# A change to a kernel

A Trainium2 kernel in raw Bass. Each change is traced through the code before it is run; then its result is given, and at the end why.

## The inputs

The reference program's inputs, by name, type and shape:

~~~text
L0_attn_x: float32 [4, 512, 128]
L0_attn_Wq: float32 [128, 128]
L0_attn_Wk: float32 [128, 128]
L0_attn_Wv: float32 [128, 128]
L0_attn_Wg: float32 [128, 128]
L0_attn_Wgk1: float32 [128, 16]
L0_attn_Wgk2: float32 [16, 128]
L0_attn_bgk2: float32 [128]
L0_attn_gamma: float32 [128]
L0_attn_beta: float32 [128]
L0_attn_Wout: float32 [128, 128]
L0_ffn_w1_w: float32 [512, 128]
L0_ffn_w1_s: float32 [512]
L0_ffn_w2_w: float32 [512, 128]
L0_ffn_w2_s: float32 [512]
L0_ffn_h1_w: float32 [512, 512]
L0_ffn_h1_s: float32 [512]
L0_ffn_h2_w: float32 [512, 512]
L0_ffn_h2_s: float32 [512]
L0_ffn_w3_w: float32 [128, 512]
L0_ffn_w3_s: float32 [128]
~~~

## The kernel

This version passes the check below. Parts that the changes do not touch are left out, as marked.

~~~python
from contextlib import ExitStack
import concourse.bass as bass
from concourse import mybir
P = 128
F32 = mybir.dt.float32
F32R = mybir.dt.float32r
ALU = mybir.AluOpType
ACT = mybir.ActivationFunctionType
EPS = 1e-5
GATE_SCALE = 1.0 / 16.0
SILU_SET, GELU_SET = "silu_and_others", "gelu_and_others"
def gla_ffn_kernel(nc, x, xT0, proj, gk1T, gk2, bias, cols, Wout, w12T, hT, w3T, w3s, out):
    B, L, HID = x.shape
    RANK = gk1T.shape[0]
    D_HID = w12T.shape[2]
    HEADS = 16
    DH = HID // HEADS
    TILES = L // P
    OB = D_HID // P
    HALF = P // 2
    assert HID == P and L == 512 and DH == 8 and OB == 4
    with ExitStack() as ctx:
        def sb(name, shape, dt=F32):
            return ctx.enter_context(nc.sbuf_tensor(name, shape, dt))
        def sem(name):
            return ctx.enter_context(nc.semaphore(name))
        def arena(name, nbytes, *tensors):
            base = -(-nc.sbuf_base // 32) * 32
            slab = sb(name, [P, nbytes // 4])
            return [nc.alloc_sbuf_tensor_at(n, shape, dt, offset=base + off) for n, shape, dt, off in tensors]
        ROW = L * 4
# ... lines 32 to 53 left out
        VECS = 4 * OB + 3
# ... lines 55 to 75 left out
        q_swap = nc.dram_tensor("q_swap", [2, B - 1, HALF, L], F32).ap()
# ... lines 77 to 95 left out
        SLOTS = 3
# ... lines 97 to 102 left out
        e_var = sb("e_var", [P, TILES])
        e_rstd = sb("e_rstd", [P, TILES])
        A = [ctx.enter_context(nc.psum_tensor(f"att{i}", [P, L], F32)) for i in range(4)]
        F = [ctx.enter_context(nc.psum_tensor(f"ffn{i}", [P, L], F32)) for i in range(4)]
# ... lines 107 to 199 left out
        e_mv_ready = sem("e_mv_ready")
        e_var_ready = sem("e_var_ready")
        e_rstd_ready = sem("e_rstd_ready")
        e_minus_ready = sem("e_minus_ready")
        e_shift_ready = sem("e_shift_ready")
        w3_tok_loaded = sem("w3_tok_loaded")
        w3_scaled = sem("w3_scaled")
# ... lines 207 to 214 left out
        def tile(j):
            return slice(j * P, (j + 1) * P)
        def flat(t):
            return t.rearrange("p a d -> p (a d)")
# ... lines 219 to 224 left out
        WG = len(weight_groups)
        ALL_BLOCKS = [(layer, o) for layer in range(3) for o in range(OB)]
        ON_POOL = [(0, 0), (0, 1), (0, 2), (1, 0), (1, 1)]
        ON_DVE = [(0, 3), (1, 2), (1, 3), (2, 1), (2, 0), (2, 2), (2, 3)]
        hidden = ((f1_hi, f1_lo), (f2_hi, f2_lo), (f1_hi, f1_lo))
        LAYER_2_BANK = (0, 2, 3, 1)
        def rested(b, layer, o):
            side, order = (pool_rested, ON_POOL) if (layer, o) in ON_POOL else (dve_rested, ON_DVE)
            return side, len(order) * b + order.index((layer, o)) + 1
        def out_bank(layer, o):
            return F[((2 * o + 1) % 4, o, LAYER_2_BANK[o])[layer]]
        def full_block(layer, o):
            if (layer, o) not in ON_POOL:
                return out_bank(layer, o)[:]
            return full[:, o % SLOTS]
        W3_BANK, Y_BANK = F[2], A[0]
        def q_bank(b, k):
            first_row = isinstance(b, int) and b == 0
            return A[k % 2 if first_row else 1 - k % 2]
        LAST_HID = (A[2], A[3], A[1], A[0])
        X_BANK = (None, F[0], F[1], F[2])
        Z_BANK = (A[3], F[3], F[0], F[1])
        KV_BANKS = ((A[1], A[2]), (F[3], F[2]), (F[3], F[2]), (F[3], F[2]))
        Q_BANK = (A[0], F[0], F[0], A[1])
        G_BANK = (F[1], F[0], F[2], F[3])
# ... lines 250 to 275 left out
            def store_out(b):
                sp.wait_ge(out_ready, TILES * (b + 1) + 1)
                sp.dma_start(out_rows[b], out_tok[:, b]).then_inc(out_stored, 16)
# ... lines 279 to 292 left out
        def _(pool):
# ... lines 294 to 301 left out
            rep_v = rep_f[:].rearrange("p k (h v) -> p k h v", v=DH)
            nc.gpsimd.affine_select(out=rep_v, in_=rep_v, compare_op=ALU.not_equal, fill=1.0, base=0,
                                    pattern=[[-1, DH // 2], [-(DH // 2), HEADS], [0, DH]],
                                    channel_multiplier=1).then_inc(rep_half, 1)
            pool.wait_ge(rep_half, 1)
            nc.gpsimd.affine_select(out=rep_v, in_=rep_v, compare_op=ALU.not_equal, fill=1.0, base=-HALF,
                                    pattern=[[-1, DH // 2], [-(DH // 2), HEADS], [0, DH]],
                                    channel_multiplier=1).then_inc(consts_ready, 1)
            nc.gpsimd.memset(half_neg[:], -0.5).then_inc(consts_ready, 1)
            nc.gpsimd.memset(eps[:], EPS).then_inc(consts_ready, 1)
            nc.gpsimd.memset(ones[:], 1.0).then_inc(consts_ready, 1)
            pool.wait_ge(consts_zero, 3)
            nc.gpsimd.affine_select(out=center[:], in_=center[:], compare_op=ALU.not_equal, fill=1.0 - 1.0 / P, base=0,
                                    pattern=[[-1, P]], channel_multiplier=1).then_inc(consts_ready, 1)
            pool.wait_ge(consts_ready, 6)
            def outer_products(b, tiles):
                for j in tiles:
                    if j == 0:
                        if not (isinstance(b, int) and b == 0):
                            pool.wait_ge(uT_ready, DH * b)
                    pool.wait_ge(kv_copied, 2 * b + j // 2 + 1)
                    k_b = kv_tok[:, b, j, 0:HID].rearrange("p (h k) -> p k h", k=DH)
                    v_b = kv_tok[:, b, j, HID:2 * HID].rearrange("p (h v) -> p h v", v=DH)
                    nc.gpsimd.tensor_tensor(
                        u_tok[:, j].rearrange("p k (h v) -> p k h v", v=DH),
                        v_b.unsqueeze(1).to_broadcast([P, DH, HEADS, DH]),
                        k_b.unsqueeze(3).to_broadcast([P, DH, HEADS, DH]), ALU.mult).then_inc(u_ready, 1)
            def sum_over_k(b, ks):
                for k in ks:
                    pool.wait_ge(y_ready, DH * b + k + 1)
                    if k == 1:
                        if not (isinstance(b, int) and b == 0):
                            pool.wait_ge(oT_ready, b)
                        first = y[:, 0]
                    else:
                        pool.wait_ge(summed, (DH - 3) * b + k - 1)
                        first = o_acc[:]
                    nc.gpsimd.tensor_tensor(o_acc[:], first, y[:, k % 4], ALU.add).then_inc(summed, 1)
            def rstd_of(b, var, var_ready, rstd, rstd_ready):
                pool.wait_ge(var_ready, b + 1)
                nc.gpsimd.tensor_tensor(rstd[:], var[:], half_neg[:], ALU.pow).then_inc(rstd_ready, 1)
            def o_rstd_of(b):
                rstd_of(b, o_var, o_var_ready, o_rstd, o_rstd_ready)
            def r_rstd_of(b):
                rstd_of(b, r_var, r_var_ready, r_rstd, r_rstd_ready)
            def e_rstd_of(b):
                pool.wait_ge(out_ready, TILES * b + 1)
                rstd_of(b, e_var, e_var_ready, e_rstd, e_rstd_ready)
                pool.wait_ge(e_rstd_ready, b + 1)
                pool.wait_ge(e_minus_ready, b + 1)
                nc.gpsimd.tensor_tensor(e_shift[:], e_minus[:], e_rstd[:], ALU.mult).then_inc(e_shift_ready, 1)
            def rest(b, layer, o):
                if layer == 0:
                    pool.wait_ge(f1_hi_ready, OB * b + o + 1)
                    pool.wait_ge(f1_ready, OB * b + o + 1)
                else:
                    pool.wait_ge(gelu_ready, 2 * OB * b + OB * (layer - 1) + o + 1)
                hi, lo = hidden[layer]
                nc.gpsimd.tensor_tensor(lo[:, o], full_block(layer, o), hi[:, o].bitcast(F32),
                                        ALU.subtract).then_inc(pool_rested, 1)
            def weight_lo(n):
                raw, hi, lo, (raw_loaded, hi_loaded) = weight_groups[n]
                pool.wait_ge(raw_loaded, 16)
                pool.wait_ge(hi_loaded, 16)
                nc.gpsimd.tensor_tensor(lo, raw, hi.bitcast(F32), ALU.subtract).then_inc(wT_lo_ready, 1)
            def first_layer(b, follows):
                rest(b, 0, 0)
                rest(b, 0, 1)
                rest(b, 0, 2)
                if follows:
                    sum_over_k(b + 1, (1, 2))
            def attention_end(a, tiles, last_tiles):
                o_rstd_of(a)
                if a >= 2:
                    e_rstd_of(a - 2)
                outer_products(a + 1, tiles)
                r_rstd_of(a)
                outer_products(a + 1, last_tiles)
            def ffn_middle(b, follows):
                sum_over_k(b + 1, range(3, DH - 2))
                rest(b, 1, 0)
                rest(b, 1, 1)
                if follows:
                    outer_products(b + 2, (0, 1))
            pool.dma_start(w12_hi[:], w12T).then_inc(w12_hi_loaded, 16)
            pool.dma_start(h_hi[:, 0], hT[:, 0]).then_inc(h1_hi_loaded, 16)
            pool.dma_start(h_hi[:, 1], hT[:, 1]).then_inc(h2_hi_loaded, 16)
            pool.dma_start(w3_hi[:], w3T).then_inc(w3_hi_loaded, 16)
            weight_lo(0)
            weight_lo(1)
            sum_over_k(0, (1,))
            weight_lo(2)
            sum_over_k(0, (2,))
            weight_lo(3)
            sum_over_k(0, (3, 4, 5))
            weight_lo(4)
            weight_lo(5)
            pool.wait_ge(o_ready, 1)
            outer_products(1, (0,))
            attention_end(0, (1, 2), (3,))
            first_layer(0, True)
            ffn_middle(0, True)
            attention_end(1, (2,), (3,))
            first_layer(1, True)
            ffn_middle(1, True)
            attention_end(2, (2,), (3,))
            first_layer(2, True)
            ffn_middle(2, False)
            attention_end(B - 1, (), ())
            first_layer(B - 1, False)
            pool.wait_ge(w3_tok_loaded, 32)
            nc.gpsimd.tensor_tensor(w3_tok[:], w3_tok[:], w3_row[:].unsqueeze(1).to_broadcast([P, OB, HID]),
                                    ALU.mult).then_inc(w3_scaled, 1)
            e_rstd_of(B - 2)
            for j in range(TILES):
                col = slice(j, j + 1)
                pool.wait_ge(e_var_ready, B + j)
                nc.gpsimd.tensor_tensor(e_rstd[:, col], e_var[:, col], half_neg[:, col],
                                        ALU.pow).then_inc(e_rstd_ready, 1)
                if j < TILES - 1:
                    pool.wait_ge(e_rstd_ready, B + j)
                    pool.wait_ge(e_minus_ready, B + j)
                    pool.wait_ge(out_ready, TILES * (B - 1) + 1)
                    nc.gpsimd.tensor_tensor(e_shift[:, col], e_minus[:, col], e_rstd[:, col],
                                            ALU.mult).then_inc(e_shift_ready, 1)
        @block.tensor
        def _(pe):
            def three_passes(ps, wh, wl, mh, ml, start=True, stop=True, before_lo=None):
                nc.tensor.matmul(ps, wh, mh, start=start, stop=False)
                nc.tensor.matmul(ps, wl, mh, start=False, stop=False)
                if before_lo is not None:
                    pe.wait_ge(*before_lo)
                return nc.tensor.matmul(ps, wh, ml, start=False, stop=stop)
            def transpose_x(b):
                pe.wait_ge(x_loaded[b], 16)
                for j in range(TILES):
                    last = nc.tensor.transpose(X_BANK[b][:, tile(j)], x_tok[:, b, j, :], ident[:])
                last.then_inc(xT_ready, 1)
            def project_kv(b):
                if b == 0:
                    pe.wait_ge(x_hi_ready, 1)
                    pe.wait_ge(x_lo_ready, 1)
                    pe.wait_ge(proj_lo_ready, 1)
                kv_h = proj_hi[:, 0:2, :].rearrange("p n c -> p (n c)")
                kv_l = proj_lo[:, 0:2, :].rearrange("p n c -> p (n c)")
                for pair in range(2):
                    if b == 1:
                        pe.wait_ge(*((z_log_ready, 2), (x_lo_ready, 4))[pair])
                    elif b >= 2:
                        pe.wait_ge(kv_copied, 2 * (b - 1) + pair + 1)
                    for half in range(2):
                        t = tile(2 * pair + half)
# ... lines 454 to 458 left out
            def project(b, n, bank, ready):
                three_passes(bank[:], proj_hi[:, n], proj_lo[:, n], x_hi[:, b], x_lo[:, b]).then_inc(ready, 1)
# ... lines 461 to 471 left out
            def project_q(b):
                pe.wait_ge(proj_lo_ready, 3)
                if b >= 1:
                    pe.wait_ge(*((z_log_ready, 3), (q_lo_ready, 2), (y_ready, DH))[b - 1])
                project(b, 2, Q_BANK[b], q_ready)
            def project_g(b):
                pe.wait_ge(*((z_log_ready, 4), (q_lo_ready, 3), (kv_copied, 2 * B), (kv_copied, 2 * B - 1))[b])
                project(b, 3, G_BANK[b], g_ready)
            def replicate_q(b, k):
                if k == 0:
                    if isinstance(b, int) and b == 0:
                        pe.wait_ge(q_lo_ready, 1)
                    else:
                        pe.wait_ge(x2_lo_ready, b)
                        for stacked in (q_stacked[0:1] if isinstance(b, int) else q_stacked[1:]):
                            pe.wait_ge(stacked, 32)
                elif k == 1:
                    if isinstance(b, int) and b == 0:
                        pe.wait_ge(kv_copied, 1)
                    else:
                        pe.wait_ge(x2_ready, TILES * b)
                        pe.wait_ge(e_sum_ready, b)
                else:
                    pe.wait_ge(y_ready, DH * b + k - 1)
                half, n = k // (DH // 2), k % (DH // 2)
                if isinstance(b, int) and b == 0:
                    part = slice(half * HALF, (half + 1) * HALF)
                    nc.tensor.matmul(q_bank(b, k)[:], rep[part, n], q_hi[part, b], start=True, stop=False)
                    nc.tensor.matmul(q_bank(b, k)[:], rep[part, n], q_lo[part, b], start=False,
                                     stop=True).then_inc(q_rep_ready, 1)
                else:
                    nc.tensor.matmul(q_bank(b, k)[:], rep[:, n], (q_hi, q_lo)[half][:, b], start=True,
                                     stop=True).then_inc(q_rep_ready, 1)
            def transpose_u(b, k):
                if k == 0:
                    pe.wait_ge(u_ready, TILES * (b + 1))
                    if not (isinstance(b, int) and b == 0):
                        pe.wait_ge(o_stats_ready, TILES * b)
                elif k == 1:
                    if isinstance(b, int) and b == 0:
                        pe.wait_ge(z_log_ready, 1)
                    else:
                        pe.wait_ge(gated, b)
                else:
                    pe.wait_ge(scanned, DH * b + k - 1)
                for j in range(TILES):
                    last = nc.tensor.transpose(A[2 + k % 2][:, tile(j)], u_tok[:, j, k], ident[:])
                last.then_inc(uT_ready, 1)
            def transpose_o(b):
                pe.wait_ge(o_ready, b + 1)
                for j in range(TILES):
                    last = nc.tensor.transpose(A[2][:, tile(j)], o_acc[:, tile(j)], ident[:])
                last.then_inc(oT_ready, 1)
            def center_o(b):
                pe.wait_ge(o_ready, b + 1)
                nc.tensor.matmul(A[3][:], center[:], o_acc[:], start=True, stop=True).then_inc(centered, 1)
            def project_beta(b):
                pe.wait_ge(silu_g_ready, b + 1)
                pe.wait_ge(wout_beta_ready, 1)
                for j in range(TILES):
                    last = nc.tensor.matmul(G_BANK[b][:, tile(j)], silu_g[:, b, tile(j)], wout_beta[:],
                                            start=True, stop=True)
                last.then_inc(beta_part_ready, 1)
            def project_out(b):
                pe.wait_ge(gated, b + 1)
                for j in range(TILES):
                    last = nc.tensor.matmul(A[0][:, tile(j)], og[:, tile(j)], wout[:], start=True, stop=True)
                last.then_inc(r_ready, 1)
            def transpose_x2(b):
                for j in range(TILES):
                    pe.wait_ge(x2_ready, TILES * b + j + 1)
                    last = nc.tensor.transpose(A[1][:, tile(j)], x2[:, j], ident[:])
                last.then_inc(x2T_ready, 1)
            def bank_read(b, layer, o):
                if layer == 0:
                    pe.wait_ge(f1_ready, OB * b + o + 1)
                else:
                    pe.wait_ge(gelu_ready, 2 * OB * b + OB * (layer - 1) + o + 1)
                if (layer, o) not in ON_POOL:
                    pe.wait_ge(*rested(b, layer, o))
            def ffn_in(b, o, with_lo):
                if o == 0:
                    pe.wait_ge(x2_hi_ready, b + 1)
                    if isinstance(b, int) and b == 0:
                        pe.wait_ge(beta_part_added, 2)
                if o == 1 and isinstance(b, int) and b == 0:
                    pe.wait_ge(beta_part_added, B)
                if o == 1:
                    pe.wait_ge(yT_ready, b + 1)
                if o >= 2:
                    pe.wait_ge(silu_a_ready, OB * b + o - 1)
                for n, ready in ((0, a_ready), (1, b_ready)):
                    bank = F[(2 * o + n) % 4]
                    if n == 1 and o >= 2:
                        bank_read(b, 0, o - 2)
                    nc.tensor.matmul(bank[:], w12_hi[:, n, tile(o)], x2_hi[:], start=True, stop=False)
                    if with_lo:
                        nc.tensor.matmul(bank[:], w12_lo[:, n, tile(o)], x2_hi[:], start=False, stop=False)
                    if o == 0 and n == 0:
                        pe.wait_ge(x2_lo_ready, b + 1)
                    nc.tensor.matmul(bank[:], w12_hi[:, n, tile(o)], x2_lo[:], start=False,
                                     stop=True).then_inc(ready, 1)
            def ffn_hidden(b, layer, o, with_lo):
                src_hi = hidden[layer - 1][0]
                bank = out_bank(layer, o)
                if layer == 1 and o in (0, 2):
                    pe.wait_ge(silu_a_ready, OB * b + OB - 1 + o // 2)
                elif layer == 1:
                    bank_read(b, 0, OB - 2 + o // 2)
                else:
                    bank_read(b, 1, LAYER_2_BANK[o])
                for c in range(OB):
                    if layer == 1:
                        pe.wait_ge(f1_hi_ready, OB * b + c + 1)
                    else:
                        pe.wait_ge(gelu_hi_ready, 2 * OB * b + c + 1)
                    nc.tensor.matmul(bank[:], h_hi[:, layer - 1, c, tile(o)], src_hi[:, c],
                                     start=(c == 0), stop=False)
                    if with_lo:
                        nc.tensor.matmul(bank[:], h_lo[:, layer - 1, c, tile(o)], src_hi[:, c],
                                         start=False, stop=False)
            def ffn_hidden_rest(b, layer, o):
                for c in range(OB):
                    pe.wait_ge(*rested(b, layer - 1, c))
                    last = nc.tensor.matmul(out_bank(layer, o)[:], h_hi[:, layer - 1, c, tile(o)],
                                            hidden[layer - 1][1][:, c], start=False, stop=(c == OB - 1))
                last.then_inc(hid_ready, 1)
            def ffn_out_hi(b, with_lo):
                bank_read(b, 2, 1)
                for c in range(OB):
                    pe.wait_ge(gelu_hi_ready, 2 * OB * b + OB + c + 1)
                    nc.tensor.matmul(W3_BANK[:], w3_hi[:, c], f1_hi[:, c], start=(c == 0), stop=False)
                    if with_lo:
                        nc.tensor.matmul(W3_BANK[:], w3_lo[:, c], f1_hi[:, c], start=False, stop=False)
            def ffn_out_rest(b):
                for c in range(OB):
                    pe.wait_ge(*rested(b, 2, c))
                    last = nc.tensor.matmul(W3_BANK[:], w3_hi[:, c], f1_lo[:, c], start=False, stop=(c == OB - 1))
                last.then_inc(w3_ready, 1)
            def last_hidden_1(with_lo):
                b = B - 1
                pe.wait_ge(o_stats_ready, TILES * B)
                pe.wait_ge(gated, B)
                pe.wait_ge(x2_lo_ready, B)
                pe.wait_ge(e_sum_ready, B)
                def hi(c, o):
                    nc.tensor.matmul(LAST_HID[o][:], h_hi[:, 0, c, tile(o)], f1_hi[:, c], start=(c == 0), stop=False)
                    if with_lo:
                        nc.tensor.matmul(LAST_HID[o][:], h_lo[:, 0, c, tile(o)], f1_hi[:, c], start=False, stop=False)
                for c in range(OB - 1):
                    pe.wait_ge(f1_hi_ready, OB * b + c + 1)
                    for o in range(OB):
                        hi(c, o)
                pe.wait_ge(last_f1_hi_ready, 1)
                for o in range(OB):
                    hi(OB - 1, o)
                    for c in range(OB):
                        pe.wait_ge(*rested(b, 0, c))
                        mm = nc.tensor.matmul(LAST_HID[o][:], h_hi[:, 0, c, tile(o)], f1_lo[:, c], start=False,
                                              stop=(c == OB - 1))
                    mm.then_inc(hid_ready, 1)
            def last_hidden_2(with_lo):
                b = B - 1
                pe.wait_ge(f1_ready, OB * B)
                pe.wait_ge(*rested(b, 0, OB - 1))
                def hi(o):
                    for c in range(OB):
                        pe.wait_ge(gelu_hi_ready, 2 * OB * b + c + 1)
                        nc.tensor.matmul(F[o][:], h_hi[:, 1, c, tile(o)], f2_hi[:, c], start=(c == 0), stop=False)
                        if with_lo:
                            nc.tensor.matmul(F[o][:], h_lo[:, 1, c, tile(o)], f2_hi[:, c], start=False, stop=False)
                def lo(o):
                    for c in range(OB):
                        pe.wait_ge(last_rested, c + 1)
                        mm = nc.tensor.matmul(F[o][:], h_hi[:, 1, c, tile(o)], f2_lo[:, c], start=False,
                                              stop=(c == OB - 1))
                    mm.then_inc(hid_ready, 1)
                hi(0)
                hi(1)
                lo(0)
                hi(2)
                lo(1)
                hi(3)
                lo(2)
                lo(3)
            def last_out():
                pe.wait_ge(w3_scaled, 1)
                for j in range(TILES):
                    for c in range(OB):
                        pe.wait_ge(last_f_ready, c + 1)
                        mm = nc.tensor.matmul(A[j][:, 0:P], last_f[:, c, tile(j)], w3_tok[:, c], start=(c == 0),
                                              stop=(c == OB - 1))
                    mm.then_inc(w3_ready, 1)
            def transpose_y(b):
                pe.wait_ge(yT_ready, b + 2)
                for j in range(TILES):
                    last = nc.tensor.transpose(Y_BANK[:, tile(j)], yT[:, tile(j)], ident[:])
                last.then_inc(y_tok_ready, 1)
            def count_lo():
                pe.wait_ge(lo_any_ready, 1)
                pe.wait_ge(q_lo_ready, B)
                for n in range(WG):
                    last = nc.tensor.matmul(A[1][0:1, 0:1], lo_any[:, n:n + 1], ones[:], start=(n == 0),
                                            stop=(n == WG - 1))
                last.then_inc(lo_count_ready, 1)
            def first_layer(b, f, with_lo, follows):
                if follows:
                    transpose_u(b + 1, 0)
                    transpose_u(b + 1, 1)
                    replicate_q(b + 1, 0)
                ffn_in(b, 0, with_lo)
                ffn_in(b, 1, with_lo)
                if f is not None:
                    transpose_y(f)
                ffn_in(b, 2, with_lo)
                if follows:
                    transpose_u(b + 1, 2)
                ffn_in(b, 3, with_lo)
                if follows:
                    replicate_q(b + 1, 1)
                    replicate_q(b + 1, 2)
                    transpose_u(b + 1, 3)
            def step(a, f, with_lo, follows):
                transpose_u(a, 4)
                ffn_hidden(f, 1, 0, with_lo)
                replicate_q(a, 3)
                ffn_hidden_rest(f, 1, 0)
                transpose_u(a, 5)
                replicate_q(a, 4)
                ffn_hidden(f, 1, 1, with_lo)
                transpose_u(a, 6)
                replicate_q(a, 5)
                ffn_hidden_rest(f, 1, 1)
                transpose_u(a, 7)
                replicate_q(a, 6)
                ffn_hidden(f, 1, 2, with_lo)
                replicate_q(a, 7)
                ffn_hidden_rest(f, 1, 2)
                ffn_hidden(f, 1, 3, with_lo)
                ffn_hidden_rest(f, 1, 3)
                ffn_hidden(f, 2, 0, with_lo)
                center_o(a)
                transpose_o(a)
                ffn_hidden(f, 2, 1, with_lo)
                project_out(a)
                ffn_hidden_rest(f, 2, 0)
                ffn_hidden_rest(f, 2, 1)
                ffn_hidden(f, 2, 2, with_lo)
                ffn_hidden_rest(f, 2, 2)
                ffn_hidden(f, 2, 3, with_lo)
                ffn_hidden_rest(f, 2, 3)
                ffn_out_hi(f, with_lo)
                transpose_x2(a)
                ffn_out_rest(f)
                first_layer(a, f, with_lo, follows)
            def rows(with_lo):
                transpose_x2(0)
                first_layer(0, None, with_lo, True)
                with pe.Fori(0, B - 2) as i:
                    step(i + 1, i, with_lo, True)
                step(B - 1, B - 2, with_lo, False)
                last_hidden_1(with_lo)
                last_hidden_2(with_lo)
                last_out()
            pe.wait_ge(gk_loaded, 48)
            nc.tensor.matmul(A[3][:, P:2 * P], wgk1T[:], wgk2[:], start=True, stop=True).then_inc(gk12_ready, 1)
            project_kv(0)
            project_z(0)
            project_q(0)
            pe.wait_ge(consts_ready, 1)
            transpose_x(1)
            transpose_u(0, 0)
            transpose_u(0, 1)
            pe.wait_ge(rep_ready, 1)
            replicate_q(0, 0)
            replicate_q(0, 1)
            transpose_x(2)
            project_z(1)
            transpose_u(0, 2)
            replicate_q(0, 2)
            transpose_x(3)
            for k in range(3, DH):
                transpose_u(0, k)
                replicate_q(0, k)
                if k == 3:
                    project_z(2)
                elif k == 4:
                    project_z(3)
                elif k == 5:
                    project_kv(1)
                elif k == 6:
                    project_q(1)
            project_kv(2)
            project_q(2)
            project_g(0)
            project_kv(3)
            project_q(3)
            transpose_o(0)
            center_o(0)
            project_g(1)
            project_beta(0)
            project_out(0)
            count_lo()
            project_g(2)
            project_beta(1)
            project_g(3)
            project_beta(2)
            project_beta(3)
            pe.wait_ge(lo_flag_ready, 1)
            exact = pe.value_load(lo_flag[0:1, 0:1], min_val=0, max_val=1)
            with pe.If(exact):
                rows(False)
            with pe.Else():
                rows(True)
        @block.scalar
        def _(act):
            def round_x(b):
                if b == 0:
                    act.wait_ge(xT0_loaded, 16)
                    nc.scalar.copy(x_hi[:, 0], xT0_raw[:]).then_inc(x_hi_ready, 1)
                else:
                    act.wait_ge(xT_ready, b)
                    nc.scalar.copy(x_hi[:, b], X_BANK[b][:]).then_inc(x_hi_ready, 1)
            def copy_kv(b):
                for pair in range(2):
                    act.wait_ge(kv_ready, 2 * b + pair + 1)
                    nc.scalar.copy(kv_tok[:, b, 2 * pair:2 * pair + 2, :].rearrange("p j c -> p (j c)"),
                                   KV_BANKS[b][pair][:]).then_inc(kv_copied, 1)
            def round_q(b):
                act.wait_ge(q_ready, b + 1)
                nc.scalar.copy(q_hi[:, b], Q_BANK[b][:]).then_inc(q_hi_ready, 1)
            def log_part(b):
                act.wait_ge(z_ready, b + 1)
                if b >= 2:
                    act.wait_ge(z_log_ready, b - 1)
                z = z_a[:, b % 2]
                nc.scalar.activation(z, Z_BANK[b][:], ACT.Abs).then_inc(z_abs_ready, 1)
                act.wait_ge(z_abs_ready, b + 1)
                nc.scalar.activation(z, z, ACT.Exp, scale=-1.0).then_inc(z_exp_ready, 1)
                act.wait_ge(z_exp_ready, b + 1)
                nc.scalar.activation(z, z, ACT.Ln, bias=1.0).then_inc(z_ln_ready, 1)
            def gates(b):
                act.wait_ge(z_log_ready, b + 1)
                nc.scalar.activation(gate[:, b], gate[:, b], ACT.Exp, scale=GATE_SCALE).then_inc(gate_ready, 1)
            def silu_of_g(b):
                act.wait_ge(g_ready, b + 1)
                nc.scalar.activation(silu_g[:, b], G_BANK[b][:], ACT.Silu).then_inc(silu_g_ready, 1)
            def fold_beta():
                act.wait_ge(wout_loaded, 16)
                act.wait_ge(vecs_loaded, 16)
                nc.scalar.activation(wout_beta[:], wout[:], ACT.Identity, scale=beta_col).then_inc(wout_beta_ready, 1)
            def keep_x2(b):
                act.wait_ge(x2_ready, TILES * (b + 1))
                nc.scalar.copy(x_tok[:, b], x2[:]).then_inc(x2_kept, 1)
            def round_x2(b):
                act.wait_ge(x2T_ready, b + 1)
                if not (isinstance(b, int) and b == 0):
                    act.wait_ge(b_ready, OB * b)
                nc.scalar.copy(x2_hi[:], A[1][:]).then_inc(x2_hi_ready, 1)
            def ffn_silu(b, o):
                act.wait_ge(a_ready, OB * b + o + 1)
                if o >= SLOTS:
                    act.wait_ge(f1_ready, OB * b + o - SLOTS + 1)
                    if (0, o - SLOTS) in ON_POOL:
                        act.wait_ge(*rested(b, 0, o - SLOTS))
                nc.scalar.activation(full[:, o % SLOTS], F[(2 * o) % 4][:], ACT.Silu,
                                     scale=scales[:, 0, o:o + 1]).then_inc(silu_a_ready, 1)
            def ffn_round(b, o):
                act.wait_ge(f1_ready, OB * b + o + 1)
                nc.scalar.copy(f1_hi[:, o], full_block(0, o)).then_inc(f1_hi_ready, 1)
# ... lines 842 to 852 left out
            def scale_y(b):
                act.wait_ge(w3_ready, b + 1)
                nc.scalar.activation(yT[:], W3_BANK[:], ACT.Identity, scale=w3_col).then_inc(yT_ready, 1)
            def out_normalise(b):
                act.wait_ge(e_rstd_ready, b + 1)
                act.wait_ge(e_shift_ready, b + 1)
                for j in range(TILES):
                    nc.scalar.activation(out_tok[:, b, j], out_tok[:, b, j], ACT.Identity, scale=e_rstd[:, j:j + 1],
                                         bias=e_shift[:, j:j + 1]).then_inc(out_ready, 1)
            def sum_lo(n):
                scratch = full[:, 0:2].rearrange("p n t -> p (n t)")
                _, _, lo, _ = weight_groups[n]
                act.wait_ge(wT_lo_ready, n + 1)
                if n >= 1:
                    act.wait_ge(lo_summed, n)
                nc.scalar.activation(scratch[:, 0:lo.shape[1]], lo.bitcast(F32), ACT.Abs,
                                     accum_out=lo_sums[:, n:n + 1]).then_inc(lo_summed, 1)
            def last_gelu_hi(o):
                act.wait_ge(hid_ready, 2 * OB * (B - 1) + o + 1)
                nc.scalar.activation(f2_hi[:, o], LAST_HID[o][:], ACT.Gelu,
                                     scale=scales[:, 2, o:o + 1]).then_inc(gelu_hi_ready, 1)
            def last_gelu(o):
                act.wait_ge(gelu_hi_ready, 2 * OB * (B - 1) + o + 1)
                nc.scalar.activation(LAST_HID[o][:], LAST_HID[o][:], ACT.Gelu,
                                     scale=scales[:, 2, o:o + 1]).then_inc(gelu_ready, 1)
            def first_layer(b):
                for o in range(OB):
                    ffn_silu(b, o)
                    if o >= 1:
                        ffn_round(b, o - 1)
                ffn_round(b, OB - 1)
                nc.scalar.preload_act_table_set(GELU_SET)
                keep_x2(b)
                for o in range(OB):
                    ffn_gelu(b, 1, o)
                    if o == 0 and b >= 2:
                        out_normalise(b - 2)
            def step(a, f):
                ffn_gelu(f, 2, 0)
                ffn_gelu(f, 2, 1)
                ffn_gelu(f, 2, 2)
                ffn_gelu(f, 2, 3)
                round_x2(a)
                nc.scalar.preload_act_table_set(SILU_SET)
                scale_y(f)
# ... lines 898 to 977 left out
            for j in range(TILES - 1):
                act.wait_ge(e_rstd_ready, B + j)
                act.wait_ge(e_shift_ready, B + j)
                nc.scalar.activation(out_tok[:, last, j], out_tok[:, last, j], ACT.Identity,
                                     scale=e_rstd[:, j:j + 1], bias=e_shift[:, j:j + 1]).then_inc(out_ready, 1)
        @block.vector
        def _(dve):
            def rest_of_x(b):
                dve.wait_ge(x_hi_ready, b + 1)
                raw = xT0_raw if b == 0 else X_BANK[b]
                nc.vector.tensor_tensor(x_lo[:, b], raw[:], x_hi[:, b].bitcast(F32),
                                        ALU.subtract).then_inc(x_lo_ready, 1)
# ... lines 990 to 999 left out
            def log_gate(b):
                dve.wait_ge(z_ln_ready, b + 1)
                nc.vector.scalar_tensor_tensor(gate[:, b], Z_BANK[b][:], 0.0, z_a[:, b % 2], ALU.min,
                                               ALU.subtract).then_inc(z_log_ready, 1)
            def rest_of_q(b):
                dve.wait_ge(q_hi_ready, b + 1)
                nc.vector.tensor_tensor(q_lo[:, b], Q_BANK[b][:], q_hi[:, b].bitcast(F32),
                                        ALU.subtract).then_inc(q_lo_ready, 1)
# ... lines 1008 to 1017 left out
            def read_out(b, k):
                dve.wait_ge(q_rep_ready, DH * b + k + 1)
                dve.wait_ge(scanned, DH * b + k + 1)
                if k >= 4:
                    dve.wait_ge(summed, (DH - 3) * b + max(k - 4, 1))
                elif not (isinstance(b, int) and b == 0):
                    dve.wait_ge(summed, (DH - 3) * b)
                    dve.wait_ge(o_ready, b)
                dst = q_bank(b, k)[:] if k == 6 else y[:, k % 4]
                nc.vector.tensor_tensor(dst, q_bank(b, k)[:], state[:, k % 3], ALU.mult).then_inc(y_ready, 1)
            def last_sums(b):
                dve.wait_ge(y_ready, DH * (b + 1))
                pair = q_bank(b, 6)[:]
                nc.vector.tensor_tensor(pair, pair, y[:, 3], ALU.add).then_inc(pair_ready, 1)
                dve.wait_ge(summed, (DH - 3) * (b + 1))
                dve.wait_ge(pair_ready, b + 1)
                nc.vector.tensor_tensor(o_acc[:], pair, o_acc[:], ALU.add).then_inc(o_ready, 1)
            def token_stats(b, bank, stats, stats_ready):
                for j in range(TILES):
                    nc.vector.bn_stats(stats[:, j], bank[:, tile(j)]).then_inc(stats_ready, 1)
            def mean_and_variance(b, stats, stats_ready, mv, mv_ready, var, var_ready):
                dve.wait_ge(stats_ready, TILES * (b + 1))
                dve.sem_inc(stats_seen, 1)
                for j in range(TILES):
                    nc.vector.bn_aggr(mv[:, j], stats[:, j]).then_inc(mv_ready, 1)
                dve.wait_ge(mv_ready, TILES * (b + 1))
                nc.vector.tensor_tensor(var[:], mv[:, :, 1], eps[:], ALU.add).then_inc(var_ready, 1)
            def normalise(dst, dst_ready, bank, mv, rstd):
                for j in range(TILES):
                    nc.vector.tensor_scalar(dst[:, j], bank[:, tile(j)], mv[:, j, 0:1], rstd[:, j:j + 1],
                                            ALU.subtract, ALU.mult).then_inc(dst_ready, 1)
            def o_token_stats(b):
                dve.wait_ge(oT_ready, b + 1)
                token_stats(b, A[2], o_stats, o_stats_ready)
            def o_mean_and_variance(b):
                mean_and_variance(b, o_stats, o_stats_ready, o_mv, o_mv_ready, o_var, o_var_ready)
            def add_beta_part(b):
                dve.wait_ge(beta_part_ready, b + 1)
                dve.wait_ge(x_loaded[b], 16)
                row = x_tok[:, b].rearrange("p j c -> p (j c)")
                nc.vector.tensor_tensor(row, G_BANK[b][:], row, ALU.add).then_inc(beta_part_added, 1)
            def apply_gate(b):
                dve.wait_ge(centered, b + 1)
                if isinstance(b, int) and b == 0:
                    dve.wait_ge(silu_g_ready, 1)
                if not (isinstance(b, int) and b == 0):
                    dve.wait_ge(r_ready, b)
                nc.vector.scalar_tensor_tensor(og[:], A[3][:], gamma_col, silu_g[:, b], ALU.mult,
                                               ALU.mult).then_inc(gated, 1)
# ... lines 1067 to 1077 left out
            def x2_normalise(b):
                dve.wait_ge(r_rstd_ready, b + 1)
                if not (isinstance(b, int) and b == 0):
                    dve.wait_ge(x2T_ready, b)
                    dve.wait_ge(x2_kept, b)
                normalise(x2, x2_ready, A[0], r_mv, r_rstd)
            def rest_of_x2(b):
                dve.wait_ge(x2_hi_ready, b + 1)
                nc.vector.tensor_tensor(x2_lo[:], A[1][:], x2_hi[:].bitcast(F32), ALU.subtract).then_inc(x2_lo_ready, 1)
            def ffn_product(b, o):
                bank = F[(2 * o + 1) % 4]
                dve.wait_ge(b_ready, OB * b + o + 1)
                dve.wait_ge(silu_a_ready, OB * b + o + 1)
                nc.vector.scalar_tensor_tensor(full_block(0, o), bank[:], scales[:, 1, o:o + 1], full[:, o % SLOTS],
                                               ALU.mult, ALU.mult).then_inc(f1_ready, 1)
            def rest(b, layer, o):
                if (layer, o) in ON_POOL:
                    return
                if layer == 0:
                    dve.wait_ge(f1_hi_ready, OB * b + o + 1)
                else:
                    dve.wait_ge(gelu_ready, 2 * OB * b + OB * (layer - 1) + o + 1)
                hi, lo = hidden[layer]
                nc.vector.tensor_tensor(lo[:, o], full_block(layer, o), hi[:, o].bitcast(F32),
                                        ALU.subtract).then_inc(dve_rested, 1)
            def add_x2(b):
                dve.wait_ge(y_tok_ready, b + 1)
                dve.wait_ge(x2_kept, b + 1)
                nc.vector.tensor_tensor(out_tok[:, b].rearrange("p j c -> p (j c)"), Y_BANK[:],
                                        x_tok[:, b].rearrange("p j c -> p (j c)"), ALU.add).then_inc(e_sum_ready, 1)
            def e_statistics(b):
                dve.wait_ge(e_sum_ready, b + 2)
                dve.sem_inc(stats_seen, 1)
                token_stats(b, out_tok[:, b].rearrange("p j c -> p (j c)"), e_stats, e_stats_ready)
            def e_mean_and_variance(b):
                mean_and_variance(b, e_stats, e_stats_ready, e_mv, e_mv_ready, e_var, e_var_ready)
                nc.vector.tensor_scalar(e_minus[:], e_mv[:, :, 0], -1.0, 1.0, ALU.mult,
                                        ALU.mult).then_inc(e_minus_ready, 1)
            def flag_lo():
                dve.wait_ge(lo_count_ready, 1)
                nc.vector.tensor_scalar(lo_flag[:], A[1][0:1, 0:1], 0.0, 1.0, ALU.is_equal,
                                        ALU.mult).then_inc(lo_flag_ready, 1)
                dve.wait_ge(lo_flag_ready, 1)
            def first_layer(b, f, follows):
                ffn_product(b, 0)
                ffn_product(b, 1)
                if f is not None:
                    add_x2(f)
                ffn_product(b, 2)
                if follows:
                    scan(b + 1, 2)
                ffn_product(b, 3)
                if follows:
                    read_out(b + 1, 1)
                rest(b, 0, 3)
                if follows:
                    scan(b + 1, 3)
                if follows:
                    read_out(b + 1, 2)
            def attention_end(a, f, e):
                scan(a, 4)
                read_out(a, 3)
                scan(a, 5)
                read_out(a, 4)
                scan(a, 6)
                read_out(a, 5)
                if e is not None:
                    e_statistics(e)
                scan(a, 7)
                read_out(a, 6)
                read_out(a, 7)
                last_sums(a)
                rest(f, 1, 2)
                apply_gate(a)
                o_token_stats(a)
                rest(f, 1, 3)
                o_mean_and_variance(a)
                if e is not None:
                    e_mean_and_variance(e)
            def make_x2(a, f):
                add_x(a)
                rest(f, 2, 1)
                rest(f, 2, 0)
                x2_normalise(a)
                rest(f, 2, 2)
                rest(f, 2, 3)
                rest_of_x2(a)
            dve.sem_inc(out_ready, 1)
            dve.sem_inc(e_sum_ready, 1)
            dve.sem_inc(yT_ready, 1)
            rest_of_x(0)
            dve.wait_ge(proj_hi_ready, 1)
            nc.vector.tensor_tensor(proj_lo[:, 0:2], proj_raw[:, 0:2], proj_hi[:, 0:2].bitcast(F32),
                                    ALU.subtract).then_inc(proj_lo_ready, 1)
            dve.wait_ge(proj_hi_ready, 2)
            nc.vector.tensor_tensor(proj_lo[:, 4], A[3][:, P:2 * P], proj_hi[:, 4].bitcast(F32),
                                    ALU.subtract).then_inc(proj_lo_ready, 1)
            dve.wait_ge(bias_hi_ready, 1)
            nc.vector.tensor_tensor(bias_lo[:], bias_row[:], bias_hi[:].bitcast(F32),
                                    ALU.subtract).then_inc(bias_lo_ready, 1)
            dve.wait_ge(proj_hi_ready, 3)
            nc.vector.tensor_tensor(proj_lo[:, 2:4], proj_raw[:, 2:4], proj_hi[:, 2:4].bitcast(F32),
                                    ALU.subtract).then_inc(proj_lo_ready, 1)
            for j in range(TILES):
                outer_product(0, j)
            log_gate(0)
            rest_of_q(0)
            rest_of_x(1)
            scan(0, 0)
            scan(0, 1)
            read_out(0, 0)
            rest_of_x(2)
            read_out(0, 1)
            scan(0, 2)
            rest_of_x(3)
            scan(0, 3)
            read_out(0, 2)
            log_gate(1)
            scan(0, 4)
            read_out(0, 3)
            scan(0, 5)
            read_out(0, 4)
            log_gate(2)
            scan(0, 6)
            read_out(0, 5)
            log_gate(3)
            scan(0, 7)
            rest_of_q(1)
            read_out(0, 6)
            read_out(0, 7)
            last_sums(0)
            rest_of_q(2)
            o_token_stats(0)
            o_mean_and_variance(0)
            apply_gate(0)
            dve.wait_ge(lo_summed, WG)
            nc.vector.tensor_scalar(lo_any[:], lo_sums[:], 0.0, 1.0, ALU.not_equal, ALU.mult).then_inc(lo_any_ready, 1)
            rest_of_q(3)
            add_beta_part(0)
            add_x(0)
            flag_lo()
            add_beta_part(1)
            x2_normalise(0)
            add_beta_part(2)
            rest_of_x2(0)
            add_beta_part(3)
            scan(1, 0)
            scan(1, 1)
            read_out(1, 0)
            first_layer(0, None, True)
            attention_end(1, 0, None)
            with dve.Fori(0, B - 2) as i:
                make_x2(i + 1, i)
                scan(i + 2, 0)
                scan(i + 2, 1)
                read_out(i + 2, 0)
                first_layer(i + 1, i, True)
                attention_end(i + 2, i + 1, i)
            make_x2(B - 1, B - 2)
            last = B - 1
            ffn_product(last, 0)
            ffn_product(last, 1)
            add_x2(B - 2)
            ffn_product(last, 2)
            dve.wait_ge(b_ready, OB * B)
            dve.wait_ge(silu_a_ready, OB * B)
            nc.vector.scalar_tensor_tensor(f1_hi[:, 3], F[3][:], scales[:, 1, 3:4], last_full[:],
                                           ALU.mult, ALU.mult).then_inc(last_f1_hi_ready, 1)
            dve.wait_ge(last_f1_hi_ready, 1)
            nc.vector.scalar_tensor_tensor(F[3][:], F[3][:], scales[:, 1, 3:4], last_full[:],
                                           ALU.mult, ALU.mult).then_inc(f1_ready, 1)
            dve.wait_ge(f1_ready, OB * B)
            nc.vector.tensor_tensor(f1_lo[:, 3], F[3][:], f1_hi[:, 3].bitcast(F32),
                                    ALU.subtract).then_inc(dve_rested, 1)
            e_statistics(B - 2)
            e_mean_and_variance(B - 2)
            for o in range(OB):
                dve.wait_ge(gelu_ready, 2 * OB * last + o + 1)
                nc.vector.tensor_tensor(f2_lo[:, o], LAST_HID[o][:], f2_hi[:, o].bitcast(F32),
                                        ALU.subtract).then_inc(last_rested, 1)
            for j in range(TILES):
                col = slice(j, j + 1)
                seen = TILES * last + j + 1
                dve.wait_ge(w3_ready, B + j)
                nc.vector.tensor_tensor(out_tok[:, last, j], A[j][:, 0:P], x2[:, j], ALU.add).then_inc(e_sum_ready, 1)
                dve.wait_ge(e_sum_ready, B + 1 + j)
                nc.vector.bn_stats(e_stats[:, j], out_tok[:, last, j]).then_inc(e_stats_ready, 1)
                dve.wait_ge(e_stats_ready, seen)
                nc.vector.bn_aggr(e_mv[:, j], e_stats[:, j]).then_inc(e_mv_ready, 1)
                dve.wait_ge(e_mv_ready, seen)
                nc.vector.tensor_tensor(e_var[:, col], e_mv[:, col, 1], eps[:, col], ALU.add).then_inc(e_var_ready, 1)
                if j < TILES - 1:
                    nc.vector.tensor_scalar(e_minus[:, col], e_mv[:, col, 0], -1.0, 1.0, ALU.mult,
                                            ALU.mult).then_inc(e_minus_ready, 1)
            dve.wait_ge(e_rstd_ready, B + TILES - 1)
            nc.vector.tensor_scalar(out_tok[:, last, 3], out_tok[:, last, 3], e_mv[:, 3, 0:1], e_rstd[:, 3:4],
                                    ALU.subtract, ALU.mult).then_inc(last_out_ready, 1)
def laid_out(inputs):
    import numpy as np
    get = {k.split("_", 1)[1]: np.asarray(v) for k, v in inputs.items()}
    D_HID, HID = get["ffn_w1_w"].shape
    OB = D_HID // HID
    x = get["attn_x"]
    channels = np.arange(HID).reshape(16, 2, HID // 32).transpose(1, 0, 2).reshape(HID)
    proj = np.stack([get["attn_Wk"], get["attn_Wv"], get["attn_Wq"][:, channels], get["attn_Wg"]], axis=1)
    cols = [get[f"ffn_{n}"].reshape(OB, HID) for n in ("w1_s", "w2_s", "h1_s", "h2_s")]
    cols += [get[n].reshape(1, HID) for n in ("ffn_w3_s", "attn_gamma", "attn_beta")]
    hT = [get[f"ffn_{n}"].T.reshape(OB, HID, D_HID) for n in ("h1_w", "h2_w")]
    laid = {
        "x": x, "xT0": x[0].T, "proj": proj, "gk1T": get["attn_Wgk1"].T, "gk2": get["attn_Wgk2"],
        "bias": get["attn_bgk2"].reshape(1, HID), "cols": np.concatenate(cols, axis=0).T,
        "wout": get["attn_Wout"], "w12T": np.stack([get["ffn_w1_w"].T, get["ffn_w2_w"].T], axis=1),
        "hT": np.stack(hT, axis=0).transpose(2, 0, 1, 3),
        "w3T": get["ffn_w3_w"].T.reshape(OB, HID, HID).transpose(1, 0, 2),
        "w3s": np.repeat(get["ffn_w3_s"].reshape(1, HID), HID, axis=0),
    }
    return {f"in_{n}": np.ascontiguousarray(a) for n, a in laid.items()}
def kernel(**inputs):
    import concourse.bacc as bacc
    from concourse.bass_utils import run_bass_kernel_spmd
    nc = bacc.Bacc("TRN2", target_bir_lowering=False, num_devices=1)
    arrays = laid_out(inputs)
    args = [nc.dram_tensor(n, a.shape, mybir.dt.from_np(a.dtype), kind="ExternalInput").ap()
            for n, a in arrays.items()]
    out = nc.dram_tensor("out_0", inputs['L0_attn_x'].shape, F32, kind="ExternalOutput").ap()
    gla_ffn_kernel(nc, *args, out)
    r = run_bass_kernel_spmd(nc, [arrays], core_ids=[0])
    return r.results[0]["out_0"]
~~~

## The check

Each version is built for the chip and then run in the instruction-level simulator with its race detector on. The run must end, and the outputs must be finite and agree with the reference within bounds. A version can fail by a data race, a semaphore race, a deadlock, NaN or inf, wrong values, a read of memory that it has not written, or a refusal by the build. The simulator fills memory that was never written with NaN and refuses most reads of bytes that still belong to an earlier tile.

## Change 1, to the kernel above

~~~diff
--- before.py
+++ after.py
@@ -372,11 +372,11 @@
                     sum_over_k(b + 1, (1, 2))
             def attention_end(a, tiles, last_tiles):
                 o_rstd_of(a)
-                if a >= 2:
-                    e_rstd_of(a - 2)
                 outer_products(a + 1, tiles)
                 r_rstd_of(a)
                 outer_products(a + 1, last_tiles)
+                if a >= 2:
+                    e_rstd_of(a - 2)
             def ffn_middle(b, follows):
                 sum_over_k(b + 1, range(3, DH - 2))
                 rest(b, 1, 0)
@@ -596,9 +596,10 @@
                     last = nc.tensor.matmul(out_bank(layer, o)[:], h_hi[:, layer - 1, c, tile(o)],
                                             hidden[layer - 1][1][:, c], start=False, stop=(c == OB - 1))
                 last.then_inc(hid_ready, 1)
-            def ffn_out_hi(b, with_lo):
-                bank_read(b, 2, 1)
-                for c in range(OB):
+            def ffn_out_hi(b, blocks, with_lo):
+                if 0 in blocks:
+                    bank_read(b, 2, 1)
+                for c in blocks:
                     pe.wait_ge(gelu_hi_ready, 2 * OB * b + OB + c + 1)
                     nc.tensor.matmul(W3_BANK[:], w3_hi[:, c], f1_hi[:, c], start=(c == 0), stop=False)
                     if with_lo:
@@ -676,7 +677,6 @@
                 last.then_inc(lo_count_ready, 1)
             def first_layer(b, f, with_lo, follows):
                 if follows:
-                    transpose_u(b + 1, 0)
                     transpose_u(b + 1, 1)
                     replicate_q(b + 1, 0)
                 ffn_in(b, 0, with_lo)
@@ -710,8 +710,8 @@
                 ffn_hidden(f, 1, 3, with_lo)
                 ffn_hidden_rest(f, 1, 3)
                 ffn_hidden(f, 2, 0, with_lo)
+                transpose_o(a)
                 center_o(a)
-                transpose_o(a)
                 ffn_hidden(f, 2, 1, with_lo)
                 project_out(a)
                 ffn_hidden_rest(f, 2, 0)
@@ -720,12 +720,16 @@
                 ffn_hidden_rest(f, 2, 2)
                 ffn_hidden(f, 2, 3, with_lo)
                 ffn_hidden_rest(f, 2, 3)
-                ffn_out_hi(f, with_lo)
+                ffn_out_hi(f, (0, 1), with_lo)
                 transpose_x2(a)
+                ffn_out_hi(f, (2, 3), with_lo)
+                if follows:
+                    transpose_u(a + 1, 0)
                 ffn_out_rest(f)
                 first_layer(a, f, with_lo, follows)
             def rows(with_lo):
                 transpose_x2(0)
+                transpose_u(1, 0)
                 first_layer(0, None, with_lo, True)
                 with pe.Fori(0, B - 2) as i:
                     step(i + 1, i, with_lo, True)
@@ -1148,10 +1152,10 @@
                 read_out(a, 7)
                 last_sums(a)
                 rest(f, 1, 2)
+                o_token_stats(a)
+                o_mean_and_variance(a)
                 apply_gate(a)
-                o_token_stats(a)
                 rest(f, 1, 3)
-                o_mean_and_variance(a)
                 if e is not None:
                     e_mean_and_variance(e)
             def make_x2(a, f):
~~~

### Trace

1. The diff, hunk by hunk.
- Pool `attention_end`: `e_rstd_of(a - 2)` moves from between `o_rstd_of(a)` and the outer products to the end. It touches `e_var`, `e_minus`, `e_rstd`, `e_shift`, `u_tok`.
- PE `ffn_out_hi`: takes `blocks`; `bank_read` only with block 0. Bank F[2].
- PE `first_layer`: loses `transpose_u(b + 1, 0)` (A[2], `uT_ready`).
- PE `step`: `transpose_o` (A[2]) now precedes `center_o` (A[3]).
- PE `step`: `ffn_out_hi` is split around `transpose_x2(a)` (A[1]), and `transpose_u(a + 1, 0)` comes before `ffn_out_rest`. `rows` gains `transpose_u(1, 0)`.
- DVE `attention_end`: stats, mean and variance come before `apply_gate` and `rest(f, 1, 3)`.

2. Split `ffn_out_hi`. The calls use blocks (0, 1), then (2, 3). `start=(c == 0)` stays on the first matmul only, and `bank_read(f, 2, 1)` precedes it. Between the halves PE writes A[1] and A[2] while the F[2] group is open. Does a `start` there spoil the sum? The Trainium skill's PSUM page limits the clearing to the bank written, so F[2] keeps its bits. `ffn_out_rest` still ends the group and increments `w3_ready`.

3. Can the split deadlock? `transpose_x2(a)` waits for `x2_ready`. DVE reaches it after `rest(f, 2, 1)` and `rest(f, 2, 0)`, which need layer-2 gelus. All four layer-2 hidden blocks are issued on PE before `ffn_out_hi`. Act runs `ffn_gelu(f, 2, 0..3)` before `round_x2(a)`, so it needs nothing from later on PE. No cycle in the printed lines.

4. `transpose_u(a + 1, 0)` before `ffn_out_rest`. With a=1 it waits for `u_ready` 12 and `o_stats_ready` 8. The twelfth `u_ready` comes from pool `outer_products(2, (3,))`, after `r_rstd_of(1)`. That needs `r_var` from DVE, which needs `project_out(1)`, earlier on PE. None needs `ffn_out_rest(1 - 1)`. A[2] was last read by `o_token_stats(1)`, which is covered by count 8. With a=3 `follows` is False and the call is absent. For row 1, `rows` issues it just before `first_layer(0, ...)`, the old position. Each row still has eight transposes in order, so the `uT_ready` counts hold.

5. `transpose_o` and `center_o` swapped. Both wait for `o_ready` a+1. `last_sums(a)` comes after the scans and read-outs on DVE, so A[2] and A[3] are free. DVE now waits for `oT_ready` first, then `centered`, matching PE's order. Nothing before them on PE waits for `rest(f, 1, 3)`: `ffn_hidden(f, 2, 0)` reads bank index 0, and `(1, 0)` is on Pool. `ffn_hidden(f, 2, 1)` needs `(1, 2)`, rested before the stats. No deadlock.

6. DVE reorder and A[3]. Could `transpose_u(b + 1, 1)` overwrite A[3] before `apply_gate` reads it? It waits for `gated` b+1, which closes that. `o_mean_and_variance` waits for `o_stats_ready` before `bn_aggr`, and for `o_mv_ready` before `o_var`. `o_rstd_of(a)` waits for `o_var_ready` a+1. `add_x`, partly left out, is not judged.

7. Pool move, forward data. Does the later `e_rstd_of` starve Act? For a=2, `out_normalise(0)` follows `ffn_gelu(2, 1, 0)`, whose matmuls need pool rests issued after `e_rstd_of(0)`. Act therefore waits on nothing in a cycle. `out_ready` 1 for b=0 is preset; b=1 needs 5, that is `out_normalise(0)` in row 2, reached after the pool's `first_layer(2)`. No deadlock.

8. Pool move, reuse of `e_var` and `e_minus`. The pool reads them here: `nc.gpsimd.tensor_tensor(rstd[:], var[:], half_neg[:], ALU.pow)` and `e_minus[:], e_rstd[:]`. DVE overwrites them in the next `e_mean_and_variance`, which has no wait for `e_rstd_ready` or `e_shift_ready`. Protection must come indirectly, from a later pool increment or through another engine that has waited for the pool's.

9. First reuse: the pool reads row 0 values in `attention_end(2)`, and DVE writes row 1 values in `attention_end(3, 2, 1)`. The `u_ready` route is gone, since `outer_products(3, (3,))` now comes first. Another remains: after `e_rstd_of(0)` the pool runs `rest(2, 0, 0..2)` and `sum_over_k(3, (1, 2))`. DVE's `last_sums(3)` waits for `summed` 20, before it writes `e_var`. This reuse is ordered.

10. Second reuse: the pool reads row 1 values in `attention_end(3, (), ())`. DVE writes row 2 values in the tail, `e_mean_and_variance(B - 2)`. Before the change, `e_rstd_of(1)` preceded `r_rstd_of(3)`. DVE's `x2_normalise(3)` waits for `r_rstd_ready` 4, ordering the pool's reads before the writes. Now `r_rstd_of(3)` comes first, so `r_rstd_ready` 4 says nothing about `e_rstd_of(1)`. The outer products are empty there.

11. Is there another path? After `e_rstd_of(1)` the pool increments only `pool_rested`, through `rest(3, 0, 0..2)`, before its tail. DVE between `x2_normalise(3)` and the tail waits for `gelu_ready` of row 2, `x2_hi_ready`, `b_ready`, `silu_a_ready`, `y_tok_ready` 3, `x2_kept` 3, and its own counts. PE's `ffn_in(3, 2)` and `ffn_in(3, 3)` call `bank_read(3, 0, 0)` and `(3, 0, 1)`; both are in ON_POOL, so only `f1_ready` is awaited. `ffn_out_rest(2)` waits for layer 2, all on DVE. PE first waits for pool rests in `last_hidden_1`, which DVE does not need before its `e_var` write.

12. One possible route remains: `silu_a_ready` 16, from Act. Ordinary `ffn_silu(b, 3)` waits for `rested(b, 0, 0)`, a pool count, which would close the race. In the last row DVE reads `last_full[:]` instead of `full[:, 0]`, so the slot reuse that required that wait is gone. The Act lines for this row are left out, as is the place of `out_normalise(1)`. If either of them precedes the last silu with such a wait, the reuse is ordered. In ordinary rows `out_normalise` comes after the first gelu, which is later than silu.

13. Does `e_statistics(B - 2)` help? It waits for `e_sum_ready` 4, raised by DVE itself in `add_x2(2)`. `stats_seen` is incremented by DVE. Neither carries pool progress. In time the pool's reads probably finish long before the writes, so the values would likely be right, but no printed wait states the order.

14. Weighing. The PE and DVE reorders close on `gated`, `o_stats_ready` and the separate PSUM banks. The fault met first would be the unordered write by DVE of `e_var` (then `e_minus`) for row 2 against the pool's reads for row 1, since the move past `r_rstd_of(3)` removed the only ordering found. The reservation is the left-out Act lines. The forecast is a data race reported by the detector.

Verdict before the run: it fails with a data race (chance of passing: 27 in 100).

### Result

The version failed with a data race.

~~~text
RaceCondition: Single-core race (core 0)
WRITE(e_var) without proper synchronization with prior op READ(e_var) which is Pool instruction #84, but this WRITE is only synchronized with Pool instructions through #83.
Prior Instruction I-344 :  PL TensorTensor wait:S[e_var_ready]>=2 out=[dt.float32@e_rstd_set:[[4, 128], [1, 4]]] in=[dt.float32@e_var_set:[[4, 128], [1, 4]], dt.float32@half_neg_set:[[4, 128], [1, 4]]] op=AluOpType.pow  update:S[e_rstd_ready]++1
Current Instruction I-3422 : DVE TensorTensor wait:S[e_mv_ready]>=12 out=[dt.float32@e_var_set:[[4, 128], [1, 4]]] in=[dt.float32@e_mv_set+1:[[8, 128], [2, 4]], dt.float32@eps_set:[[4, 128], [1, 4]]] op=AluOpType.add  update:S[e_var_ready]++1
~~~

## Trying a fix

Step 10 found it: Pool #84 is `e_rstd_of(1)`'s `pow` (`e_var_ready` 2), and the DVE write after `e_mv_ready` 12 is row 2's. `r_rstd_of(3)` precedes the moved call. DVE needs `e_shift_ready` 2 in the tail, covering the reads of both `e_var` and `e_minus`.

~~~diff
--- before.py
+++ after.py
@@ -1255,4 +1255,5 @@
                                     ALU.subtract).then_inc(dve_rested, 1)
             e_statistics(B - 2)
+            dve.wait_ge(e_shift_ready, B - 2)
             e_mean_and_variance(B - 2)
             for o in range(OB):
~~~

The second `e_shift_ready` increment follows the Pool reads of `e_var` and `e_minus` for row 1. Its inputs, `e_minus_ready` 2 and `out_ready` 5, do not depend on the DVE tail, so no cycle appears. The third increment needs `e_var_ready` 3, raised after the wait. The loop's reuse keeps its `summed` route. What remains is a second fault in left-out lines, such as `add_x` or the Act tail; a pass is the likelier outcome. Chance of passing: 80 in 100.

The patched version passed the check.

The run confirms that the pair is ordered and that no other fault shows; it was not made on a chip. One DVE wait cures the fault and keeps the whole change. It gives up the freedom of the tail's row 2 `e_mean_and_variance` to run ahead of the pool's row 1 shift; `e_statistics(B - 2)` stands before the wait and stays free. Calling `e_rstd_of(1)` ahead of `r_rstd_of(3)` in the last row only would be another place. No hunk was tested alone.

## Why change 1 failed

Before the change, `e_rstd_of(1)` stood ahead of `r_rstd_of(3)` on the pool's queue, so DVE's `dve.wait_ge(r_rstd_ready, b + 1)` in `x2_normalise(3)` also covered its reads.

The rule comes from the message and from the Trainium skill's architecture overview: engines run independently, and unsynchronised access to one memory is a real hazard. On a chip the pool could read row 2 values in place of row 1 values if it lags; that was not run.

The trace in hindsight. The forecast was right. Steps 10 and 11 decided it, and both hold. One detail in step 2 is loose and changes nothing: between the two halves of `ffn_out_hi` PE writes only A[1], and `transpose_u(a + 1, 0)` writes A[2] after the second half, with the F[2] group still open. Step 1 also lists `u_tok` for the moved call; only the outer products that the call passes touch it, which changes nothing either. Recounted: `u_ready` 12, `summed` 20 = 5 * 4, and `e_sum_ready` 4 = 1 preset plus three `add_x2`. The race falls at the second reuse, as step 10 says; step 9's first reuse is ordered by `summed` 20.

Step 12 rested on left-out Act lines. The result settles its doubt: no hidden wait there orders the pair. Step 13's "the values would likely be right" was a guess about timing and stays not run. The `e_minus` overwrite named in step 14 is closed in the patched version by the same wait.

To carry over. When an instruction moves past another on its engine's queue, list the waits on the other's semaphore that also protected the moved one's reads and writes, and find for each another path that still orders them, or add a wait. Test the last row separately, where calls between them can be empty and later increments are missing.
